# A change to a kernel

A Trainium2 kernel in raw Bass. Each change is traced through the code before it is run; then its result is given, and at the end why.

## The inputs

From the reference program:

~~~python
kernel_name = 'mk_decoder_postln_d1_seqx_r8_f72ed7'
~~~

The reference program's inputs, by name, type and shape:

~~~text
x: float32 [16, 64, 128]
ctx_1024: float32 [16, 64, 128]
L0_attn_W1: float32 [128, 384]
L0_attn_b1: float32 [384]
L0_attn_W2: float32 [128, 128]
L0_attn_b2: float32 [128]
L0_xattn_wq: float32 [128, 128]
L0_xattn_bq: float32 [128]
L0_xattn_wk: float32 [128, 128]
L0_xattn_bk: float32 [128]
L0_xattn_wv: float32 [128, 128]
L0_xattn_bv: float32 [128]
L0_xattn_wo: float32 [128, 128]
L0_xattn_bo: float32 [128]
L0_ffn_norm1_w: float32 [128]
L0_ffn_Wq: float32 [128, 128]
L0_ffn_Wk: float32 [128, 32]
L0_ffn_Wv: float32 [128, 32]
L0_ffn_Wo: float32 [128, 128]
L0_ffn_norm2_w: float32 [128]
L0_ffn_router_w: float32 [128, 8]
L0_ffn_router_b: float32 [8]
L0_ffn_W1: float32 [8, 128, 512]
L0_ffn_b1: float32 [8, 512]
L0_ffn_W2: float32 [8, 128, 512]
L0_ffn_b2: float32 [8, 512]
L0_ffn_W3: float32 [8, 512, 128]
L0_ffn_b3: float32 [8, 128]
~~~

## The kernel

This version passes the check below. Parts that the changes do not touch are left out, as marked.

~~~python
from contextlib import ExitStack
import numpy as np
import concourse.bass as bass
# ... lines 4 to 9 stand in the diff
P = 128
D = 128
S = 64
B = 16
NT = B * S // P
HD = 8
NP = 8
FF = 512
NE = 8
# ... lines 19 to 28 stand in the diff
        def sb(name, shape, dt=F32):
            return ctx.enter_context(nc.sbuf_tensor(name, shape, dt))
        def sem(name):
            return ctx.enter_context(nc.semaphore(name))
        bank = [ctx.enter_context(nc.psum_tensor(f"bank{i}", [P, 512], F32)) for i in range(8)]
        ps_score = [bank[0], bank[1]]
        ps_pt = [bank[2], bank[3]]
        ps_xt, ps_qkv, ps_o, ps_y = bank[4], bank[5], bank[6], bank[7]
        ps_v = ps_xt[:, 2 * P:3 * P]
        cst = sb("cst", [P, C_END])
        ident = cst[:, C_ID:C_ID + P]
        fold2 = cst[:, C_I2:C_I2 + S]
        mask_a = cst[:, C_MA:C_MA + 2]
        mask_p = cst[:, C_M8:C_M8 + NP]
# ... lines 43 to 55 stand in the diff
        w_q = sb("w_q", [P, 3, D])
        w_k = sb("w_k", [P, 3, D])
        w_v = sb("w_v", [P, 3, D])
# ... lines 59 to 66 left out
        q2 = sb("q2", [P, 3, 2, 2, S])
        kt = sb("kt", [P, 2, P])
        k2 = sb("k2", [P, 3, 2, NP, S])
        vbd = sb("vbd", [P, 4, 2, 4, 2, 17])
        s_sb = sb("s_sb", [P, 2, 512])
        p_sb = sb("p_sb", [P, 2, 512])
        pt_sb = sb("pt_sb", [P, 2, 512])
        smax = sb("smax", [P, 2, NP])
        rsum = sb("rsum", [P, 2, 2 * NP])
        o_sb = sb("o_sb", [P, 2, 2, NP, 2, HD])
        ot_sb = sb("ot_sb", [P, 2, P])
        res = sb("res", [P, 2, D])
        stats = sb("stats", [P, 2, 6])
# ... lines 80 to 85 stand in the diff
        w1 = sb("w1", [P, NE, FF])
        w2 = sb("w2", [P, NE, FF])
        w3 = sb("w3", [P, NE, 4, D])
        rw = sb("rw", [P, NE])
        rb = sb("rb", [P, NE])
        b_raw = sb("b_raw", [NE, 2 * FF + D])
# ... lines 92 to 114 stand in the diff
        in_ctx = sem("in_ctx")
        in_w = sem("in_w")
        in_wx = sem("in_wx")
        in_b = sem("in_b")
        in_w3rd = sem("in_w3rd")
        in_moe = sem("in_moe")
        in_brow = sem("in_brow")
        out_done = sem("out_done")
        c_base = sem("c_base")
# ... lines 124 to 126 left out
        c_zero = sem("c_zero")
        c_bqa = sem("c_bqa")
        c_rope = sem("c_rope")
# ... lines 130 to 135 stand in the diff
        pe_s = sem("pe_s")
        pe_pt = sem("pe_pt")
        pe_o = sem("pe_o")
# ... lines 139 to 153 left out
        d_res = sem("d_res")
        d_st = sem("d_st")
# ... lines 156 to 159 left out
        d_xm = sem("d_xm")
        g_k2 = sem("g_k2")
        g_rs = sem("g_rs")
# ... lines 163 to 182 stand in the diff
        def cnt_rs(n):
            return n + 1 if n < NT else (NT + 2 * (n - NT + 1) if n < 2 * NT else 3 * NT + (n - 2 * NT + 1))
        @block.sync
        def _(sp):
            tiles = "(t c) s e -> (c s) t e"
            sp.dma_start(x_tok[:, :, :], t_in["x"].rearrange(tiles, c=2)).then_inc(in_x, 16)
            sp.dma_start(w_raw[:, :], t_in["L0_attn_W1"]).then_inc(in_w, 16)
            sp.dma_start(w_o[:, 0, :], t_in["L0_attn_W2"]).then_inc(in_w, 16)
            b1 = t_in["L0_attn_b1"].rearrange("(h c d) -> c h d", c=3, d=HD)
            for c in range(3):
                sp.dma_start(bias_col[:, 0, c:c + 1], b1[c].rearrange("h (d u) -> h d u", u=1)).then_inc(in_b, 16)
            for c, n in enumerate(("bq", "bk", "bv")):
                sp.dma_start(bias_col[:, 1, c:c + 1],
                             t_in["L0_xattn_" + n].rearrange("(d u) -> d u", u=1)).then_inc(in_b, 16)
            sp.dma_start(c_tok[:, :, :], t_in["ctx_1024"].rearrange(tiles, c=2)).then_inc(in_ctx, 16)
            sp.dma_start(w1[:, :, :], t_in["L0_ffn_W1"].rearrange("e d f -> d e f")).then_inc(in_moe, 16)
            sp.dma_start(w2[:, :, :], t_in["L0_ffn_W2"].rearrange("e d f -> d e f")).then_inc(in_moe, 16)
            for e in range(NE):
                sp.dma_start(w3[:, e, :, :],
                             t_in["L0_ffn_W3"][e].rearrange("(c f) d -> f c d", f=P)).then_inc(in_moe, 16)
            sp.dma_start(rw[:, :], t_in["L0_ffn_router_w"]).then_inc(in_moe, 16)
            sp.dma_start(rb[:, :], t_in["L0_ffn_router_b"].rearrange("(a e) -> a e", a=1)
                         .to_broadcast([P, NE])).then_inc(in_moe, 16)
# ... lines 206 to 211 stand in the diff
            sp.wait_ge(out_done, 16 * NT)
        MOE_LOADS = 16 * (2 + NE + 2)
        @block.gpsimd
        def _(pool):
            g = nc.gpsimd
            g.memset(half_neg[:, :], -0.5).then_inc(c_half, 1)
# ... lines 218 to 223 left out
            pool.wait_ge(c_zero, 6)
            for s in range(3):
                for a in range(2):
                    g.tensor_tensor(bias_qa[:, s, a:a + 1], bias_col[:, s, 0:1], mask_a[:, a:a + 1],
                                    ALU.mult).then_inc(c_bqa, 1)
            def first_residual():
                pool.wait_ge(in_x, 16)
                pool.wait_ge(in_w3rd, 16 * 11)
                g.tensor_tensor(res_b[:, 0, :, :], x_tok[:, :, :],
                                bias_row[:, 0:1, :].to_broadcast([P, NT, D]), ALU.add).then_inc(c_resb, 1)
            def late_setup():
                g.tensor_tensor(rope_c[:, :], cst[:, C_COS:C_COS + D], w_norm[:, 0, :], ALU.mult).then_inc(c_rope, 1)
                g.tensor_tensor(rope_s[:, :], cst[:, C_SIN:C_SIN + D], w_norm[:, 0, :], ALU.mult).then_inc(c_rope, 1)
                for i, w in enumerate((w_k, w_v)):
                    g.tensor_copy(w[:, 2, :].rearrange("e (g r d) -> e g r d", r=4, d=HD),
                                  wkv_raw[:, i, :].rearrange("e (g u d) -> e g u d", u=1, d=HD)
# ... lines 240 to 252 stand in the diff
                    pool.wait_ge(pe_s, 2 * (n - 2))
                g.tensor_tensor(
                    k2[:, n % 3, :, :, :],
                    kt[:, n % 2, :].rearrange("c (b u k) -> c b u k", b=2, u=1).to_broadcast([P, 2, NP, S]),
                    mask_p.rearrange("c (v p u) -> c v p u", v=1, u=1).to_broadcast([P, 2, NP, S]),
                    ALU.mult).then_inc(g_k2, 1)
            links = [0]
            def link():
                links[0] += 1
                pool.wait_ge(g_rq, links[0])
            def row_scale(n):
                s, i = n // NT, n % 2
                r = rstd[:, i, :]
                if s < 2:
# ... lines 267 to 271 left out
                    g.tensor_scalar(r[:, 0:1], mv[:, i, 1:2], LN_EPS, None, ALU.add).then_inc(g_rq, 1)
                    link()
                    g.tensor_tensor(r[:, 1:2], r[:, 0:1], half_neg[:, :], ALU.pow).then_inc(g_rs, 1)
                    if s == 1:
                        pool.wait_ge(g_rs, cnt_rs(n) - 1)
                        g.tensor_tensor(r[:, 2:3], r[:, 1:2], r[:, 1:2], ALU.mult).then_inc(g_rq, 1)
                        link()
                        g.tensor_tensor(r[:, 2:3], r[:, 2:3], mv[:, i, 1:2], ALU.mult).then_inc(g_rq, 1)
                        link()
                        g.tensor_scalar(r[:, 2:3], r[:, 2:3], RMS_EPS, None, ALU.add).then_inc(g_rq, 1)
                        link()
                        g.tensor_tensor(r[:, 3:4], r[:, 2:3], half_neg[:, :], ALU.pow).then_inc(g_rs, 1)
                else:
                    pool.wait_ge(a_sq, n - 2 * NT + 1)
                    pool.wait_ge(d_ra, 2 * NT)
                    if n - 2 >= 2 * NT:
                        pool.wait_ge(d_xm, n - 2 - 2 * NT + 1)
                    g.tensor_scalar(r[:, 0:1], rstd_sum(n), 1.0 / D, RMS_EPS, ALU.mult, ALU.add).then_inc(g_rq, 1)
                    link()
                    g.tensor_tensor(r[:, 1:2], r[:, 0:1], half_neg[:, :], ALU.pow).then_inc(g_rs, 1)
            def add_bias(n):
# ... lines 293 to 298 stand in the diff
            for it in range(STEPS + 3):
                if it >= 3:
                    row_scale(it - 3)
                if it + 2 < STEPS:
                    expand_keys(it + 2)
                if it >= 4:
                    add_bias(it - 4)
                if it == 3:
                    late_setup()
# ... lines 308 to 318 stand in the diff
            def turn(o, i, idn):
                return mm(o, i, idn, start=True, stop=True, is_transpose=True)
            def turn_x(n):
# ... lines 322 to 332 left out
                src = (x_tok, x1, xr)[s]
                m = turn(ps_xt[:, 0:P], src[:, t, :], ident)
                if s == 1:
                    m = turn(ps_xt[:, P:2 * P], c_tok[:, t, :], ident)
                m.then_inc(pe_xt, 1)
            def project(n):
# ... lines 339 to 353 left out
                mm(ps_v, kv, w_v[:, s, :], start=True, stop=True).then_inc(pe_qkv, 1)
            def scores(n, b):
# ... lines 356 to 362 left out
                mm(ps_score[b][:, :], q2[:, i, b, :, :].rearrange("c a q -> c (a q)"),
                   k2[:, i, b, :, :].rearrange("c p k -> c (p k)"), start=False, stop=True).then_inc(pe_s, 1)
            def turn_p(n, b):
# ... lines 366 to 369 left out
                for j in range(4):
                    k = turn(ps_pt[b][:, j * P:(j + 1) * P], p_sb[:, b, j * P:(j + 1) * P], ident)
                k.then_inc(pe_pt, 1)
            def values(n, b):
# ... lines 374 to 379 left out
                for j in range(4):
                    c = b * 136 + j * 34
                    k = mm(ps_o[:, c:c + 34], pt_sb[:, b, j * P:(j + 1) * P],
                           vbd[:, i, b, j, :, :].rearrange("k p c -> k (p c)"), start=True, stop=True)
                k.then_inc(pe_o, 1)
            def turn_o(n):
                i = n % 2
                pe.wait_ge(d_o, 2 * (n + 1))
                if n >= 1:
                    pe.wait_ge(d_res, n)
                for b in range(2):
                    k = mm(ps_y[:, b * S:(b + 1) * S], o_sb[:, i, b, :, :, :].rearrange("q p a d -> q (p a d)"),
                           fold2, start=True, stop=True)
                k.then_inc(pe_ot, 1)
            def out_proj(n):
# ... lines 395 to 400 stand in the diff
            pe.wait_ge(in_wx, 64)
            for c in range(4):
                k = turn(ps_pt[0][:, c * P:(c + 1) * P], wx_raw[:, c, :], ident)
# ... lines 404 to 408 left out
            for it in range(STEPS + 2):
                if it < STEPS:
                    scores(it, 0)
                    scores(it, 1)
                if it + 2 < STEPS:
                    turn_x(it + 2)
                if 1 <= it <= STEPS:
                    turn_p(it - 1, 0)
                    turn_p(it - 1, 1)
                if it + 2 < STEPS:
                    project(it + 2)
                if 2 <= it:
                    turn_o(it - 2)
                if 1 <= it <= STEPS:
                    values(it - 1, 0)
# ... lines 424 to 475 stand in the diff
            act.dma_start(cst[:, :], consts).then_inc(in_cst, 16)
            for c, n in enumerate(("wq", "wk", "wv", "wo")):
                act.dma_start(wx_raw[:, c, :], t_in["L0_xattn_" + n]).then_inc(in_wx, 16)
            for r, n in ((bias_row[:, 0, :], "L0_attn_b2"), (bias_row[:, 1, :], "L0_xattn_bo"),
                         (w_norm[:, 0, :], "L0_ffn_norm1_w"), (w_norm[:, 1, :], "L0_ffn_norm2_w")):
                act.dma_start(r, t_in[n].rearrange("(a e) -> a e", a=1).to_broadcast([P, D])).then_inc(in_w3rd, 16)
# ... lines 482 to 485 left out
            act.dma_start(b_raw[:, 0:FF], t_in["L0_ffn_b1"]).then_inc(in_w3rd, 16)
            act.dma_start(b_raw[:, FF:2 * FF], t_in["L0_ffn_b2"]).then_inc(in_w3rd, 16)
            act.dma_start(b_raw[:, 2 * FF:], t_in["L0_ffn_b3"]).then_inc(in_w3rd, 16)
            def copy_xt(n):
# ... lines 490 to 493 left out
                A(xt[:, n % 2, 0:w, :].rearrange("c x t -> c (x t)"), ps_xt[:, 0:w * P], ACT.Copy).then_inc(a_xt, 1)
            def copy_qk(n):
# ... lines 496 to 503 left out
                A(kt[:, i, :], ps_qkv[:, P:2 * P], ACT.Identity, bias=bias_col[:, s, 1:2]).then_inc(a_k, 1)
# ... lines 505 to 507 left out
            def exponent(n, b):
# ... lines 509 to 512 left out
                A(p_sb[:, b, :], s_sb[:, b, :], ACT.Exp, scale=SCALE).then_inc(a_p, 1)
            def copy_pt(n, b):
# ... lines 515 to 518 left out
                A(pt_sb[:, b, :], ps_pt[b][:, :], ACT.Copy).then_inc(a_pt, 1)
            def copy_ot(n):
# ... lines 521 to 524 left out
                A(ot_sb[:, n % 2, :], ps_y[:, 0:P], ACT.Identity, bias=bias_col[:, s, 2:3]).then_inc(a_ot, 1)
            def square(n):
                t = n - 2 * NT
                act.wait_ge(d_res, n + 1)
# ... lines 529 to 532 left out
                A(sq[:, :], h3[:, t, :], ACT.Square, accum_out=mv[:, n % 2, 0:1]).then_inc(a_sq, 1)
# ... lines 534 to 537 left out
            for c, w in enumerate((w_q, w_k, w_v, w_o)):
                k = A(w[:, 1, :], ps_pt[0][:, c * P:(c + 1) * P], ACT.Copy)
# ... lines 540 to 542 left out
            for it in range(STEPS + 3):
                if it - 3 >= 2 * NT:
                    square(it - 3)
                if it + 2 < STEPS:
                    copy_xt(it + 2)
                if it < STEPS:
                    exponent(it, 0)
                if 1 <= it <= STEPS:
                    copy_pt(it - 1, 0)
                    copy_pt(it - 1, 1)
                if it < STEPS:
                    exponent(it, 1)
                if 2 <= it < STEPS + 2:
# ... lines 556 to 579 stand in the diff
            def row_max(n, b):
                m = 2 * n + b
                dve.wait_ge(pe_s, m + 1)
                if m >= 2:
                    dve.wait_ge(d_s, m - 1)
                v.tensor_reduce(smax[:, b, :], ps_score[b][:, :].rearrange("q (p k) -> q p k", k=S),
                                AX.X, ALU.max).then_inc(d_mx, 1)
            def minus_max(n, b):
# ... lines 588 to 591 left out
                v.tensor_tensor(s_sb[:, b, :].rearrange("q (p k) -> q p k", k=S),
                                ps_score[b][:, :].rearrange("q (p k) -> q p k", k=S),
                                smax[:, b, :].rearrange("q (p u) -> q p u", u=1).to_broadcast([P, NP, S]),
                                ALU.subtract).then_inc(d_s, 1)
            def copy_v(n):
                i = n % 4
                dve.wait_ge(pe_qkv, n + 1)
                if n == 0:
                    dve.wait_ge(c_zero, 6)
                if n >= 4:
                    dve.wait_ge(pe_o, 2 * (n - 3))
                for b in range(2):
                    for p2 in range(2):
                        v.tensor_copy(vbd[p2 * S:(p2 + 1) * S, i, b, :, p2, 0:16],
                                      ps_v[b * S:(b + 1) * S, :]
                                      .rearrange("k (j p c) -> k j p c", p=2, c=16)[:, :, p2, :]).then_inc(d_v, 1)
            def norm_o(n):
# ... lines 609 to 618 left out
                for a in range(2):
                    q = slice(a * S, (a + 1) * S)
                    v.tensor_tensor(o_sb[q, i, :, :, a, :], o[q, :, :, a * HD:(a + 1) * HD],
                                    rsum[q, i, :].rearrange("q (b p u) -> q b p u", b=2, u=1)
                                    .to_broadcast([S, 2, NP, HD]), ALU.mult).then_inc(d_o, 1)
            def add_res(n):
                s, t, i = n // NT, n % NT, n % 2
                dve.wait_ge(pe_y, n + 1)
                if s < 2:
# ... lines 628 to 630 left out
                    v.tensor_tensor(res[:, i, :], ps_y[:, P:2 * P], res_b[:, s, t, :], ALU.add).then_inc(d_res, 1)
                    dve.wait_ge(d_res, n + 1)
                    v.bn_stats(stats[:, i, :], res[:, i, :]).then_inc(d_st, 1)
                    dve.wait_ge(d_st, n + 1)
                    if n >= 2:
                        dve.wait_ge(g_rs, cnt_rs(n - 2))
                    v.bn_aggr(mv[:, i, :], stats[:, i, :]).then_inc(d_mv, 1)
                else:
                    dve.wait_ge(d_x, NT + t + 1)
                    v.tensor_tensor(h3[:, t, :], ps_y[:, P:2 * P], x2[:, t, :], ALU.add).then_inc(d_res, 1)
            def finish(n):
                s, t, i = n // NT, n % NT, n % 2
                dve.wait_ge(g_rs, cnt_rs(n))
                if s < 2:
                    v.tensor_scalar((x1, x2)[s][:, t, :], res[:, i, :], mv[:, i, 0:1], rstd[:, i, 1:2],
                                    ALU.subtract, ALU.mult).then_inc(d_x, 1)
                if s == 1:
# ... lines 648 to 652 left out
                    for r, w in ((rope_a, rope_c), (rope_b, rope_s)):
                        v.scalar_tensor_tensor(r[:, :], x2[:, t, :], rstd[:, i, 3:4], w[:, :],
                                               ALU.mult, ALU.mult).then_inc(d_ra, 1)
# ... lines 656 to 659 left out
                    v.tensor_tensor(xr[:, t, 0:half], ra[:, :, 0], rbb[:, :, 1], ALU.subtract).then_inc(d_xr, 1)
                    v.tensor_tensor(xr[:, t, half:D], rbb[:, :, 0], ra[:, :, 1], ALU.add).then_inc(d_xr, 1)
                if s == 2:
                    v.scalar_tensor_tensor(xm[:, t, :], h3[:, t, :], rstd[:, i, 1:2], w_norm[:, 1, :],
                                           ALU.mult, ALU.mult).then_inc(d_xm, 1)
            v.memset(vbd[:, :, :, :, :, :], 0.0).then_inc(c_zero, 1)
            v.memset(o_sb[:, :, :, :, :, :], 0.0).then_inc(c_zero, 1)
            dve.wait_ge(c_zero, 2)
            v.memset(vbd[0:S, :, :, :, 0, 16:17], 1.0).then_inc(c_zero, 1)
# ... lines 669 to 677 stand in the diff
                if 2 <= it < STEPS + 2:
                    norm_o(it - 2)
                if it >= 3:
                    add_res(it - 3)
                if it < STEPS:
# ... lines 683 to 686 left out
                if it + 2 < STEPS:
# ... lines 688 to 690 left out
            chain = [0]
            def link(ins):
# ... lines 693 to 699 stand in the diff
                return ap.rearrange("q (t u) -> q t u", u=1).to_broadcast(full)
            dve.wait_ge(in_moe, MOE_LOADS)
# ... lines 702 to 711 stand in the diff
                link(v.tensor_tensor(rt[:, 1, :, :], rt[:, 0, :, :], order, ALU.mult))
                link(v.tensor_reduce(rv[:, 7, :], rt[:, 1, :, :], AX.X, ALU.max))
                link(v.tensor_tensor(one_hot, rt[:, 1, :, :], bc(rv[:, 7, :]), ALU.is_equal))
            pick(lg, rv[:, 0, :], rt[:, 2, :, :])
            link(v.scalar_tensor_tensor(rt[:, 3, :, :], rt[:, 2, :, :], -3.0e38, lg, ALU.mult, ALU.add))
# ... lines 717 to 758 stand in the diff
    c[:, C_ID:C_ID + P] = np.eye(P)
    c[r, C_I2 + r % S] = 1
    q, k = r[:, None] % S, np.arange(512)[None, :] % S
    c[:, C_MASK:C_MASK + 512] = np.where(k <= q, 0.0, -1e30)
    half = P // 2
    theta = (np.float32(1.0) / np.float32(10000.0) ** (np.arange(half, dtype=np.float32) / np.float32(half)))
    ang = (r % S).astype(np.float32)[:, None] * theta[None, :].astype(np.float32)
    c[:, C_COS:C_COS + P] = np.repeat(np.cos(ang), 2, axis=1)
# ... lines 767 to 772 stand in the diff
    from concourse.bass_utils import run_bass_kernel_spmd
    nc = bacc.Bacc("TRN2", target_bir_lowering=False, num_devices=1)
    arrays, t_in = {}, {}
    for name, a in inputs.items():
        a = np.ascontiguousarray(a)
        arrays["in_" + name] = a
        t_in[name] = nc.dram_tensor("in_" + name, a.shape, mybir.dt.from_np(a.dtype), kind="ExternalInput").ap()
    arrays["in_consts"] = _consts()
    consts = nc.dram_tensor("in_consts", (P, C_END), F32, kind="ExternalInput").ap()
    out = nc.dram_tensor("out", (B, S, D), F32, kind="ExternalOutput").ap()
# ... lines 783 to 785 left out
~~~

## The check

Each version is built for the chip and then run in the instruction-level simulator with its race detector on. The run must end, and the outputs must be finite and agree with the reference within bounds. A version can fail by a data race, a semaphore race, a deadlock, NaN or inf, wrong values, a read of memory that it has not written, or a refusal by the build. The simulator fills memory that was never written with NaN and refuses most reads of bytes that still belong to an earlier tile.

## Change 1, to the kernel above

~~~diff
--- before.py
+++ after.py
@@ -4,6 +4,7 @@
 from concourse import mybir
 F32 = mybir.dt.float32
 BF16 = mybir.dt.bfloat16
+I32 = mybir.dt.int32
 ALU = mybir.AluOpType
 ACT = mybir.ActivationFunctionType
 AX = mybir.AxisListType
@@ -19,10 +20,27 @@
 SCALE = float(HD) ** -0.5
 STAGES = 3
 STEPS = STAGES * NT
-RT_EXP = 13
+RT_EXP = 12
 LN_EPS = 1e-5
 RMS_EPS = 1e-6
-C_ID, C_I2, C_MASK, C_COS, C_SIN, C_MA, C_M8, C_END = 0, 128, 192, 704, 832, 960, 962, 970
+NG = 26
+NJ = 24
+C_ID = 0
+C_I2 = C_ID + P
+C_MASK = C_I2 + S
+C_COS = C_MASK + 512
+C_SIN = C_COS + D
+C_MA = C_SIN + D
+C_M8 = C_MA + 2
+C_IOTA = C_M8 + NP
+C_TRI = C_IOTA + P
+C_J = C_TRI + P
+C_K = C_J + NG
+C_LT = C_K + NE
+C_P = C_LT + NE * NE
+C_T = C_P + 1
+C_ORD = C_T + 2 * NT
+C_END = C_ORD + NE
 def decoder_kernel(nc, t_in, consts, out):
     ctx = ExitStack()
     with ctx:
@@ -43,13 +61,13 @@
         ident_bf = sb("ident_bf", [P, P], BF16)
         mask_bf = sb("mask_bf", [P, 512], BF16)
         ones_bf = sb("ones_bf", [3, P], BF16)
-        x_tok = sb("x_tok", [P, NT, D])
-        c_tok = sb("c_tok", [P, NT, D])
+        early = sb("early", [P, 4, NT, D])
+        x_tok, c_tok, res_b = early[:, 0], early[:, 1], early[:, 2:4]
+        xg = early[:, :].rearrange("q a t e -> q (a t) e")
         x1 = sb("x1", [P, NT, D])
         x2 = sb("x2", [P, NT, D])
         xr = sb("xr", [P, NT, D])
         h3 = sb("h3", [P, NT, D])
-        res_b = sb("res_b", [P, 2, NT, D])
         w_raw = sb("w_raw", [P, 3 * D])
         wx_raw = sb("wx_raw", [P, 4, D])
         wkv_raw = sb("wkv_raw", [P, 2, 32])
@@ -80,6 +98,7 @@
         mv = sb("mv", [P, 2, 2])
         rstd = sb("rstd", [P, 2, 4])
         half_neg = sb("half_neg", [P, 1])
+        all_in = sb("all_in", [P, 1])
         rope_a = sb("rope_a", [P, D])
         rope_b = sb("rope_b", [P, D])
         sq = sb("sq", [P, D])
@@ -92,23 +111,44 @@
         b_hi = sb("b_hi", [NE, 2 * FF + D], BF16)
         b_mid = sb("b_mid", [NE, 2 * FF + D], BF16)
         b_lo = sb("b_lo", [NE, 2 * FF + D], BF16)
-        b_r1 = sb("b_r1", [NE, 2 * FF + D])
-        b_r2 = sb("b_r2", [NE, 2 * FF + D])
         b_row = sb("b_row", [3, NE, 2 * FF + D], BF16)
         xm = sb("xm", [P, NT, D])
         xmt = sb("xmt", [P, NT, D])
         logit = sb("logit", [P, NT, NE])
         rt = sb("rt", [P, 8, NT, NE])
         rv = sb("rv", [P, 8, NT])
-        comb = sb("comb", [P, NT, NE])
-        silu = sb("silu", [P, 2, FF])
-        hh = sb("hh", [P, 2, FF])
-        ht = sb("ht", [P, 2, FF])
-        acc = sb("acc", [P, NT, D])
+        sel = sb("sel", [P, NT, NE], BF16)
+        tri_bf = sb("tri_bf", [P, P], BF16)
+        iota_bf = sb("iota_bf", [P, P], BF16)
+        all1_bf = sb("all1_bf", [P, P], BF16)
+        over = sb("over", [P, NE, NE])
+        n_tiles = sb("n_tiles", [P, NE])
+        first = sb("first", [P, NE])
+        ex_f = sb("ex_f", [1, NJ, NE])
+        ex_n = sb("ex_n", [1, NJ])
+        ex_i = sb("ex_i", [1, NJ], I32)
+        last_i = sb("last_i", [1, 2], I32)
+        dest = sb("dest", [P, NT, NE])
+        slot_f = sb("slot_f", [P, 2, NT])
+        slot_i = sb("slot_i", [P, 2, NT], I32)
+        part_i = sb("part_i", [P, 2, 2 * NT], I32)
+        part_f = sb("part_f", [P, 2, 2 * NT])
+        lo_hot = sb("lo_hot", [P, 2 * NT, P], BF16)
+        hi_hot = sb("hi_hot", [P, 2 * NT, NG])
+        hi_p = sb("hi_p", [P, 2 * NT, NG], BF16)
+        hi_t = sb("hi_t", [P, 2 * NT, NG], BF16)
+        tok_i = sb("tok_i", [P, NG], I32)
+        xs = sb("xs", [P, 2, P])
+        xgt = sb("xgt", [P, 2, P])
+        silu, hh, ht = s_sb, p_sb, pt_sb
+        eo = sb("eo", [P, NJ, D])
+        yg = k2[:, :, :, :, :].rearrange("q s b p k -> q (s b p k)")[:, 0:2 * NT * D].rearrange(
+            "q (c e) -> q c e", e=D)
+        acc = xr
         fstats = sb("fstats", [P, NT, 6])
         fmv = sb("fmv", [P, NT, 2])
         frstd = sb("frstd", [P, NT, 2])
-        base = sb("base", [P, NT, D])
+        base = x2
         y_out = x1
         in_cst = sem("in_cst")
         in_x = sem("in_x")
@@ -130,6 +170,7 @@
         c_resb = sem("c_resb")
         c_bparts = sem("c_bparts")
         c_half = sem("c_half")
+        c_hot = sem("c_hot")
         pe_wx = sem("pe_wx")
         pe_xt = sem("pe_xt")
         pe_qkv = sem("pe_qkv")
@@ -163,20 +204,39 @@
         g_rq = sem("g_rq")
         d_fmv = sem("d_fmv")
         g_frs = sem("g_frs")
-        pe_xmt = sem("pe_xmt")
-        a_xmt = sem("a_xmt")
+        d_ord = sem("d_ord")
+        pe_rt_turn = sem("pe_rt_turn")
+        a_rt_copy = sem("a_rt_copy")
         pe_lg = sem("pe_lg")
         d_lg = sem("d_lg")
         d_rt = sem("d_rt")
         a_rt = sem("a_rt")
+        pe_rank = sem("pe_rank")
+        pe_tok = sem("pe_tok")
+        d_sel = sem("d_sel")
+        d_ex = sem("d_ex")
+        d_xs = sem("d_xs")
+        d_hot = sem("d_hot")
+        d_tok = sem("d_tok")
+        xm_out = sem("xm_out")
+        y_zero = sem("y_zero")
+        y_out_s = sem("y_out_s")
+        g_all = sem("g_all")
+        g_gather = sem("g_gather")
+        g_yg = [sem(f"g_yg{t}") for t in range(NT)]
+        pe_xgt = sem("pe_xgt")
+        a_xgt = sem("a_xgt")
         pe_h = sem("pe_h")
         a_silu = sem("a_silu")
         d_hh = sem("d_hh")
         pe_ht = sem("pe_ht")
         a_ht = sem("a_ht")
         pe_e = sem("pe_e")
+        d_eo = sem("d_eo")
         d_acc = sem("d_acc")
         d_fin = sem("d_fin")
+        xm_d = nc.dram_tensor("xm_scratch", (NT * P, D), F32, kind="Internal").ap()
+        y_d = nc.dram_tensor("y_scratch", (NJ * P, D), F32, kind="Internal").ap()
         block = ctx.enter_context(nc.Block())
         def rstd_sum(n):
             return mv[:, n % 2, 0:1]
@@ -206,6 +266,18 @@
             sp.wait_ge(c_bparts, 5)
             for k, part in enumerate((b_hi, b_mid, b_lo)):
                 sp.dma_start(b_row[k:k + 1, :, :], part[:, :]).then_inc(in_brow, 16)
+            sp.wait_ge(c_zero, 7)
+            sp.dma_start(y_d.rearrange("(a q) e -> q a e", q=P), eo[:, :, :]).then_inc(y_zero, 16)
+            for t in range(NT):
+                sp.wait_ge(d_xm, t + 1)
+                sp.dma_start(xm_d[t * P:(t + 1) * P, :], xm[:, t, :]).then_inc(xm_out, 16)
+            sp.wait_ge(y_zero, 16)
+            sp.wait_ge(d_ex, 1)
+            last = sp.value_load(last_i[0:1, 0:1], min_val=NT - 1, max_val=NJ // 2 - 1)
+            with sp.Fori(0, last + 1) as i:
+                sp.wait_ge(d_eo, 2 * i + 2)
+                sp.dma_start(y_d.rearrange("(a q) e -> q a e", q=P)[:, bass.ds(i * 2, 2), :],
+                             eo[:, bass.ds(i * 2, 2), :]).then_inc(y_out_s, 16)
             for t in range(NT):
                 sp.wait_ge(d_fin, t + 1)
                 sp.dma_start(out.rearrange(tiles, c=2)[:, t, :], y_out[:, t, :]).then_inc(out_done, 16)
@@ -240,13 +312,13 @@
                                   .to_broadcast([P, 4, 4, HD])).then_inc(c_wq, 1)
                 g.tensor_copy(b_hi[:, :], b_raw[:, :]).then_inc(c_bparts, 1)
                 pool.wait_ge(c_bparts, 1)
-                g.tensor_tensor(b_r1[:, :], b_raw[:, :], b_hi[:, :], ALU.subtract).then_inc(c_bparts, 1)
+                g.tensor_tensor(b_raw[:, :], b_raw[:, :], b_hi[:, :], ALU.subtract).then_inc(c_bparts, 1)
                 pool.wait_ge(c_bparts, 2)
-                g.tensor_copy(b_mid[:, :], b_r1[:, :]).then_inc(c_bparts, 1)
+                g.tensor_copy(b_mid[:, :], b_raw[:, :]).then_inc(c_bparts, 1)
                 pool.wait_ge(c_bparts, 3)
-                g.tensor_tensor(b_r2[:, :], b_r1[:, :], b_mid[:, :], ALU.subtract).then_inc(c_bparts, 1)
+                g.tensor_tensor(b_raw[:, :], b_raw[:, :], b_mid[:, :], ALU.subtract).then_inc(c_bparts, 1)
                 pool.wait_ge(c_bparts, 4)
-                g.tensor_copy(b_lo[:, :], b_r2[:, :]).then_inc(c_bparts, 1)
+                g.tensor_copy(b_lo[:, :], b_raw[:, :]).then_inc(c_bparts, 1)
             def expand_keys(n):
                 pool.wait_ge(a_k, n + 1)
                 if n >= 3:
@@ -293,6 +365,11 @@
                 if n < NT:
                     pool.wait_ge(d_x, n + 1)
                     g.tensor_tensor(res_b[:, 1, n, :], x1[:, n, :], bias_row[:, 1, :], ALU.add).then_inc(c_resb, 1)
+            def last_scale(t):
+                pool.wait_ge(d_fmv, t + 1)
+                g.tensor_scalar(frstd[:, t, 0:1], fmv[:, t, 1:2], LN_EPS, None, ALU.add).then_inc(g_frs, 1)
+                pool.wait_ge(g_frs, 2 * t + 1)
+                g.tensor_tensor(frstd[:, t, 1:2], frstd[:, t, 0:1], half_neg[:, :], ALU.pow).then_inc(g_frs, 1)
             expand_keys(0)
             expand_keys(1)
             first_residual()
@@ -308,11 +385,25 @@
             for t in range(NT):
                 pool.wait_ge(d_res, 2 * NT + t + 1)
                 g.tensor_tensor(base[:, t, :], h3[:, t, :], x2[:, t, :], ALU.add).then_inc(c_base, 1)
+            pool.wait_ge(xm_out, 16 * NT)
+            pool.wait_ge(d_tok, 1)
+            for j in range(NG):
+                pool.indirect_dma_start(xg[:, j, :], None, xm_d[:, :],
+                                        bass.IndirectOffsetOnAxis(ap=tok_i[:, j:j + 1], axis=0)).then_inc(g_gather, 16)
+                if j % 2 == 1:
+                    pool.wait_ge(g_gather, 16 * (j + 1))
+            last = pool.value_load(last_i[0:1, 0:1], min_val=NT - 1, max_val=NJ // 2 - 1)
+            pool.wait_ge(y_out_s, last * 16 + 16)
+            g.tensor_tensor(all_in[:, :], half_neg[:, :], half_neg[:, :], ALU.mult).then_inc(g_all, 1)
+            pool.wait_ge(g_all, 1)
             for t in range(NT):
-                pool.wait_ge(d_fmv, t + 1)
-                g.tensor_scalar(frstd[:, t, 0:1], fmv[:, t, 1:2], LN_EPS, None, ALU.add).then_inc(g_frs, 1)
-                pool.wait_ge(g_frs, 2 * t + 1)
-                g.tensor_tensor(frstd[:, t, 1:2], frstd[:, t, 0:1], half_neg[:, :], ALU.pow).then_inc(g_frs, 1)
+                for k in range(2):
+                    pool.indirect_dma_start(yg[:, 2 * t + k, :], None, y_d[:, :],
+                                            bass.IndirectOffsetOnAxis(ap=slot_i[:, k, t:t + 1], axis=0)).then_inc(g_yg[t], 16)
+                if t >= 2:
+                    last_scale(t - 2)
+            last_scale(NT - 2)
+            last_scale(NT - 1)
         @block.tensor
         def _(pe):
             mm = nc.tensor.matmul
@@ -395,6 +486,17 @@
                 s, i = n // NT, n % 2
                 pe.wait_ge(a_ot, n + 1)
                 mm(ps_y[:, P:2 * P], ot_sb[:, i, :], w_o[:, s, :], start=True, stop=True).then_inc(pe_y, 1)
+            def route_turn(h):
+                for t in range(4 * h, 4 * h + 4):
+                    pe.wait_ge(d_xm, t + 1)
+                    k = turn(ps_pt[h][:, (t % 4) * P:(t % 4 + 1) * P], xm[:, t, :], ident)
+                k.then_inc(pe_rt_turn, 1)
+            def route_logits(h):
+                pe.wait_ge(a_rt_copy, h + 1)
+                pe.wait_ge(in_moe, MOE_LOADS)
+                for t in range(4 * h, 4 * h + 4):
+                    k = mm(ps_qkv[:, t * NE:(t + 1) * NE], xmt[:, t, :], rw[:, :], start=True, stop=True)
+                k.then_inc(pe_lg, 1)
             pe.wait_ge(in_cst, 16)
             turn_x(0)
             project(0)
@@ -424,52 +526,96 @@
                     values(it - 1, 1)
                 if 2 <= it:
                     out_proj(it - 2)
+                if it == STEPS:
+                    route_turn(0)
+            route_turn(1)
+            route_logits(0)
+            route_logits(1)
+            ps_rank, ps_count, ps_tok = bank[6][:, 0:NT * NE], bank[6][:, NT * NE:NT * NE + NE], bank[7][:, 0:NG]
+            pe.wait_ge(d_sel, 1)
+            pe.wait_ge(c_hot, 3)
+            mm(ps_rank, tri_bf[:, :], sel[:, :, :].rearrange("q t e -> q (t e)"), start=True, stop=False)
+            for t in range(NT - 1):
+                u = NT - 1 - t
+                mm(bank[6][:, (t + 1) * NE:NT * NE], all1_bf[:, :],
+                   sel[:, t:t + 1, :].to_broadcast([P, u, NE]), start=False, stop=(t == NT - 2))
             for t in range(NT):
-                pe.wait_ge(d_xm, t + 1)
-                if t >= 1:
-                    pe.wait_ge(a_xmt, t)
-                turn(ps_xt[:, 0:P], xm[:, t, :], ident).then_inc(pe_xmt, 1)
-                pe.wait_ge(a_xmt, t + 1)
-                if t == 0:
-                    pe.wait_ge(in_moe, MOE_LOADS)
-                mm(ps_qkv[:, t * NE:(t + 1) * NE], xmt[:, t, :], rw[:, :], start=True, stop=True).then_inc(pe_lg, 1)
+                k = mm(ps_count, all1_bf[:, :], sel[:, t, :], start=(t == 0), stop=(t == NT - 1))
+            k.then_inc(pe_rank, 1)
+            pe.wait_ge(d_hot, 2)
+            for c in range(2 * NT):
+                pe.wait_ge(d_hot, 3 + c)
+                mm(ps_tok, lo_hot[:, c, :], hi_p[:, c, :], start=(c == 0), stop=False)
+                k = mm(ps_tok, lo_hot[:, c, :], hi_t[:, c, :], start=False, stop=(c == 2 * NT - 1))
+            k.then_inc(pe_tok, 1)
             ps_h1, ps_h2 = [bank[0], bank[2]], [bank[1], bank[3]]
-            ps_ht, ps_e = bank[4], [bank[5], bank[6]]
-            def up(i):
-                t, e = i // NE, i % NE
-                if i >= 2:
-                    pe.wait_ge(d_hh, i - 1)
+            ps_ht, ps_e, ps_xgt = bank[4], [bank[5], bank[6]], bank[7]
+            def turn_slots():
+                for u in range(2):
+                    k = turn(ps_xgt[:, u * P:(u + 1) * P], xs[:, u, :], ident)
+                k.then_inc(pe_xgt, 1)
+            def expert(j):
+                return pe.value_load(ex_i[0:1, bass.ds(j, 1)], min_val=0, max_val=NE - 1)
+            def up(u, e):
                 for dst, w, c in ((ps_h1, w1, 0), (ps_h2, w2, FF)):
-                    mm(dst[i % 2][:, :], ones_bf[:, :], b_row[:, e, c:c + FF], start=True, stop=False)
-                    k = mm(dst[i % 2][:, :], xmt[:, t, :], w[:, e, :], start=False, stop=True)
+                    mm(dst[u][:, :], xgt[:, u, :], w[:, bass.ds(e, 1), :].rearrange("d a f -> d (a f)"),
+                       start=True, stop=False)
+                    k = mm(dst[u][:, :], ones_bf[:, :],
+                           b_row[:, bass.ds(e, 1), c:c + FF].rearrange("d a f -> d (a f)"), start=False, stop=True)
                 k.then_inc(pe_h, 1)
-            def turn_h(i):
-                pe.wait_ge(d_hh, i + 1)
-                if i >= 1:
-                    pe.wait_ge(a_ht, i)
+            def turn_h(u):
                 for c in range(4):
-                    k = turn(ps_ht[:, c * P:(c + 1) * P], hh[:, i % 2, c * P:(c + 1) * P], ident)
+                    k = turn(ps_ht[:, c * P:(c + 1) * P], hh[:, u, c * P:(c + 1) * P], ident)
                 k.then_inc(pe_ht, 1)
-            def down(i):
-                e = i % NE
-                pe.wait_ge(a_ht, i + 1)
-                if i >= 2:
-                    pe.wait_ge(d_acc, i - 1)
-                dst = ps_e[i % 2][:, 0:D]
-                mm(dst, ones_bf[:, :], b_row[:, e, 2 * FF:2 * FF + D], start=True, stop=False)
+            def down(u, e):
+                dst = ps_e[u][:, 0:D]
                 for c in range(4):
-                    k = mm(dst, ht[:, i % 2, c * P:(c + 1) * P], w3[:, e, c, :], start=False, stop=(c == 3))
-                k.then_inc(pe_e, 1)
+                    mm(dst, ht[:, u, c * P:(c + 1) * P], w3[:, bass.ds(e, 1), c, :].rearrange("d a f -> d (a f)"),
+                       start=(c == 0), stop=False)
+                mm(dst, ones_bf[:, :], b_row[:, bass.ds(e, 1), 2 * FF:2 * FF + D].rearrange("d a f -> d (a f)"),
+                   start=False, stop=True).then_inc(pe_e, 1)
             pe.wait_ge(in_brow, 48)
-            pe.wait_ge(d_lg, 1)
-            N = NT * NE
-            for i in range(N + 2):
-                if i < N:
-                    up(i)
-                if 1 <= i <= N:
-                    turn_h(i - 1)
-                if i >= 2:
-                    down(i - 2)
+            pe.wait_ge(in_moe, MOE_LOADS)
+            pe.wait_ge(d_ex, 1)
+            pe.wait_ge(d_tok, 1)
+            ea, eb = expert(0), expert(1)
+            pe.wait_ge(d_xs, 1)
+            turn_slots()
+            pe.wait_ge(a_xgt, 1)
+            up(0, ea)
+            up(1, eb)
+            pe.wait_ge(d_hh, 1)
+            turn_h(0)
+            pe.wait_ge(d_xs, 2)
+            turn_slots()
+            pe.wait_ge(a_ht, 1)
+            down(0, ea)
+            last = pe.value_load(last_i[0:1, 0:1], min_val=NT - 1, max_val=NJ // 2 - 1)
+            with pe.Fori(0, last) as i:
+                ea, eb, before = expert(2 * i + 2), expert(2 * i + 3), expert(2 * i + 1)
+                pe.wait_ge(a_xgt, i + 2)
+                pe.wait_ge(d_hh, 2 * i + 1)
+                up(0, ea)
+                pe.wait_ge(d_hh, 2 * i + 2)
+                pe.wait_ge(a_ht, 2 * i + 1)
+                turn_h(1)
+                up(1, eb)
+                pe.wait_ge(d_hh, 2 * i + 3)
+                pe.wait_ge(a_ht, 2 * i + 2)
+                turn_h(0)
+                pe.wait_ge(d_xs, i + 3)
+                turn_slots()
+                pe.wait_ge(d_eo, 2 * i + 1)
+                down(1, before)
+                pe.wait_ge(a_ht, 2 * i + 3)
+                down(0, ea)
+            e_last = expert(2 * last + 1)
+            pe.wait_ge(d_hh, 2 * last + 2)
+            pe.wait_ge(a_ht, 2 * last + 1)
+            turn_h(1)
+            pe.wait_ge(a_ht, 2 * last + 2)
+            pe.wait_ge(d_eo, 2 * last)
+            down(1, e_last)
         @block.scalar
         def _(act):
             A = nc.scalar.activation
@@ -556,24 +702,45 @@
                     copy_ot(it - 2)
                 if it + 2 < STEPS:
                     copy_qk(it + 2)
-            act.wait_ge(d_res, STEPS)
-            for t in range(NT):
-                act.wait_ge(pe_xmt, t + 1)
-                A(xmt[:, t, :], ps_xt[:, 0:P], ACT.Copy).then_inc(a_xmt, 1)
+            for h in range(2):
+                act.wait_ge(pe_rt_turn, h + 1)
+                A(xmt[:, 4 * h:4 * h + 4, :].rearrange("c t q -> c (t q)"), ps_pt[h][:, :], ACT.Copy).then_inc(a_rt_copy, 1)
             act.wait_ge(d_rt, RT_EXP)
             A(rv[:, 3, :], rv[:, 2, :], ACT.Exp).then_inc(a_rt, 1)
-            N = NT * NE
-            for i in range(N + 1):
-                if i < N:
-                    act.wait_ge(pe_h, i + 1)
-                    if i >= 2:
-                        act.wait_ge(d_hh, i - 1)
-                    A(silu[:, i % 2, :], (bank[0], bank[2])[i % 2][:, :], ACT.Silu).then_inc(a_silu, 1)
-                if i >= 1:
-                    act.wait_ge(pe_ht, i)
-                    if i >= 3:
-                        act.wait_ge(pe_e, i - 2)
-                    A(ht[:, (i - 1) % 2, :], bank[4][:, :], ACT.Copy).then_inc(a_ht, 1)
+            ps_h1 = [bank[0], bank[2]]
+            def copy_slots():
+                A(xgt[:, :, :].rearrange("c u q -> c (u q)"), bank[7][:, 0:2 * P], ACT.Copy).then_inc(a_xgt, 1)
+            def gate(u):
+                A(silu[:, u, :], ps_h1[u][:, :], ACT.Silu).then_inc(a_silu, 1)
+            def copy_ht(u):
+                A(ht[:, u, :], bank[4][:, :], ACT.Copy).then_inc(a_ht, 1)
+            act.wait_ge(pe_xgt, 1)
+            copy_slots()
+            for u in range(2):
+                act.wait_ge(pe_h, u + 1)
+                gate(u)
+            act.wait_ge(pe_ht, 1)
+            copy_ht(0)
+            act.wait_ge(pe_xgt, 2)
+            copy_slots()
+            act.wait_ge(d_ex, 1)
+            last = act.value_load(last_i[0:1, 0:1], min_val=NT - 1, max_val=NJ // 2 - 1)
+            with act.Fori(0, last) as i:
+                act.wait_ge(pe_h, 2 * i + 3)
+                act.wait_ge(d_hh, 2 * i + 1)
+                gate(0)
+                act.wait_ge(pe_ht, 2 * i + 2)
+                act.wait_ge(d_eo, 2 * i + 1)
+                copy_ht(1)
+                act.wait_ge(pe_h, 2 * i + 4)
+                act.wait_ge(d_hh, 2 * i + 2)
+                gate(1)
+                act.wait_ge(pe_ht, 2 * i + 3)
+                copy_ht(0)
+                act.wait_ge(pe_xgt, i + 3)
+                copy_slots()
+            act.wait_ge(pe_ht, 2 * last + 2)
+            copy_ht(1)
         @block.vector
         def _(dve):
             v = nc.vector
@@ -669,9 +836,13 @@
             v.memset(vbd[S:P, :, :, :, 1, 16:17], 1.0).then_inc(c_zero, 1)
             v.memset(ones_bf[:, :], 1.0).then_inc(c_zero, 1)
             v.memset(bias_col[:, 2, :], 0.0).then_inc(c_zero, 1)
+            v.memset(eo[:, :, :], 0.0).then_inc(c_zero, 1)
+            v.memset(all1_bf[:, :], 1.0).then_inc(c_hot, 1)
             dve.wait_ge(in_cst, 16)
             v.tensor_copy(ident_bf[:, :], ident).then_inc(c_bf, 1)
             v.tensor_copy(mask_bf[:, :], cst[:, C_MASK:C_MASK + 512]).then_inc(c_bf, 1)
+            v.tensor_copy(tri_bf[:, :], cst[:, C_TRI:C_TRI + P]).then_inc(c_hot, 1)
+            v.tensor_copy(iota_bf[:, :], cst[:, C_IOTA:C_IOTA + P]).then_inc(c_hot, 1)
             copy_v(0)
             copy_v(1)
             for it in range(STEPS + 3):
@@ -693,7 +864,7 @@
                 chain[0] += 1
                 ins.then_inc(d_rt, 1)
                 dve.wait_ge(d_rt, chain[0])
-            dve.wait_ge(pe_lg, NT)
+            dve.wait_ge(pe_lg, 2)
             full = [P, NT, NE]
             lg = logit[:, :, :]
             def bc(ap):
@@ -702,10 +873,7 @@
             v.tensor_tensor(lg, ps_qkv[:, 0:NT * NE].rearrange("q (t e) -> q t e", e=NE), rb[:, :].rearrange("q (u e) -> q u e", u=1).to_broadcast(full),
                             ALU.add).then_inc(d_lg, 1)
             dve.wait_ge(d_lg, 1)
-            order = rt[:, 7, :, :]
-            for e in range(NE):
-                k = v.memset(rt[:, 7, :, e:e + 1], float(NE - e))
-            link(k)
+            order = cst[:, C_ORD:C_ORD + NE].rearrange("q (u e) -> q u e", u=1).to_broadcast(full)
             def pick(src, vmax, one_hot):
                 link(v.tensor_reduce(vmax, src, AX.X, ALU.max))
                 link(v.tensor_tensor(rt[:, 0, :, :], src, bc(vmax), ALU.is_equal))
@@ -717,42 +885,113 @@
             pick(rt[:, 3, :, :], rv[:, 1, :], rt[:, 4, :, :])
             link(v.tensor_tensor(rv[:, 2, :], rv[:, 1, :], rv[:, 0, :], ALU.subtract))
             assert chain[0] == RT_EXP, chain
+            v.tensor_tensor(sel[:, :, :], rt[:, 2, :, :], rt[:, 4, :, :], ALU.add).then_inc(d_sel, 1)
             dve.wait_ge(a_rt, 1)
             link(v.tensor_scalar(rv[:, 4, :], rv[:, 3, :], 1.0, None, ALU.add))
             link(v.reciprocal(rv[:, 5, :], rv[:, 4, :]))
             link(v.tensor_tensor(rv[:, 6, :], rv[:, 3, :], rv[:, 5, :], ALU.mult))
-            link(v.tensor_tensor(rt[:, 5, :, :], rt[:, 2, :, :], bc(rv[:, 5, :]), ALU.mult))
-            link(v.tensor_tensor(rt[:, 6, :, :], rt[:, 4, :, :], bc(rv[:, 6, :]), ALU.mult))
-            link(v.tensor_tensor(comb[:, :, :], rt[:, 5, :, :], rt[:, 6, :, :], ALU.add))
-            N = NT * NE
-            for i in range(N + 2):
-                if i < N:
-                    dve.wait_ge(a_silu, i + 1)
-                    if i >= 2:
-                        dve.wait_ge(pe_ht, i - 1)
-                    v.tensor_tensor(hh[:, i % 2, :], (bank[1], bank[3])[i % 2][:, :], silu[:, i % 2, :],
-                                    ALU.mult).then_inc(d_hh, 1)
-                if i >= 2:
-                    j = i - 2
-                    t, e = j // NE, j % NE
-                    dve.wait_ge(pe_e, j + 1)
-                    if j >= 1:
-                        dve.wait_ge(d_acc, j)
-                    src = base if e == 0 else acc
-                    if e == 0:
-                        dve.wait_ge(c_base, t + 1)
-                    v.scalar_tensor_tensor(acc[:, t, :], (bank[5], bank[6])[j % 2][:, 0:D], comb[:, t, e:e + 1],
-                                           src[:, t, :], ALU.mult, ALU.add).then_inc(d_acc, 1)
-            dve.wait_ge(d_acc, N)
-            for t in range(NT):
-                v.bn_stats(fstats[:, t, :], acc[:, t, :]).then_inc(d_st, 1)
-            for t in range(NT):
-                dve.wait_ge(d_st, 2 * NT + t + 1)
-                v.bn_aggr(fmv[:, t, :], fstats[:, t, :]).then_inc(d_fmv, 1)
-            for t in range(NT):
+            dve.wait_ge(pe_rank, 1)
+            sq8 = [P, NE, NE]
+            def rows(c, n):
+                return cst[:, c:c + n].rearrange("q (u e) -> q u e", u=1)
+            link(v.tensor_tensor(over[:, :, :],
+                                 bank[6][:, NT * NE:NT * NE + NE].rearrange("q (e u) -> q e u", u=1).to_broadcast(sq8),
+                                 rows(C_K, NE).to_broadcast(sq8), ALU.is_gt))
+            link(v.tensor_reduce(n_tiles[:, :], over[:, :, :], AX.X, ALU.add))
+            link(v.tensor_tensor(over[:, :, :], rows(C_LT, NE * NE).rearrange("q u (e f) -> q (u e) f", f=NE),
+                                 n_tiles[:, :].rearrange("q (u e) -> q u e", u=1).to_broadcast(sq8), ALU.mult))
+            link(v.tensor_reduce(first[:, :], over[:, :, :], AX.X, ALU.add))
+            link(v.scalar_tensor_tensor(dest[:, :, :], first[:, :].rearrange("q (u e) -> q u e", u=1).to_broadcast(full),
+                                        float(P), bank[6][:, 0:NT * NE].rearrange("q (t e) -> q t e", e=NE),
+                                        ALU.mult, ALU.add))
+            for k in range(2):
+                link(v.tensor_tensor(rt[:, k, :, :], rt[:, 2 + 2 * k, :, :], dest[:, :, :], ALU.mult))
+                link(v.tensor_reduce(slot_f[:, k, :], rt[:, k, :, :], AX.X, ALU.add))
+            sf = slot_f[:, :, :].rearrange("q k t -> q (k t)")
+            si = slot_i[:, :, :].rearrange("q k t -> q (k t)")
+            link(v.tensor_copy(si, sf))
+            link(v.tensor_scalar(part_i[:, 0, :], si, P - 1, None, ALU.bitwise_and))
+            link(v.tensor_scalar(part_i[:, 1, :], si, 7, None, ALU.logical_shift_right))
+            link(v.tensor_copy(part_f[:, :, :], part_i[:, :, :]))
+            hot = [P, 2 * NT, NG]
+            link(v.tensor_tensor(hi_hot[:, :, :], rows(C_J, NG).to_broadcast(hot),
+                                 part_f[:, 1, :].rearrange("q (c u) -> q c u", u=1).to_broadcast(hot), ALU.is_equal))
+            v.tensor_scalar(hi_p[:, :, :], hi_hot[:, :, :], cst[:, C_P:C_P + 1], None, ALU.mult).then_inc(d_hot, 1)
+            v.tensor_tensor(hi_t[:, :, :], hi_hot[:, :, :],
+                            cst[:, C_T:C_T + 2 * NT].rearrange("q (c u) -> q c u", u=1).to_broadcast(hot),
+                            ALU.mult).then_inc(d_hot, 1)
+            dve.wait_ge(c_hot, 3)
+            for c in range(2 * NT):
+                v.tensor_scalar(lo_hot[:, c, :], iota_bf[:, :], part_f[:, 0, c:c + 1], None,
+                                ALU.is_equal).then_inc(d_hot, 1)
+            ex = [1, NJ, NE]
+            link(v.tensor_tensor(ex_f[:, :, :], first[0:1, :].rearrange("q (u e) -> q u e", u=1).to_broadcast(ex),
+                                 cst[0:1, C_J:C_J + NJ].rearrange("q (j u) -> q j u", u=1).to_broadcast(ex), ALU.is_le))
+            link(v.tensor_reduce(ex_n[:, :], ex_f[:, :, :], AX.X, ALU.add))
+            link(v.tensor_scalar(ex_i[:, :], ex_n[:, :], -1.0, None, ALU.add))
+            link(v.scalar_tensor_tensor(last_i[:, 1:2], first[0:1, NE - 1:NE], -1.0, n_tiles[0:1, NE - 1:NE],
+                                        ALU.add, ALU.add))
+            v.tensor_scalar(last_i[:, 0:1], last_i[:, 1:2], 1, None, ALU.logical_shift_right).then_inc(d_ex, 1)
+            dve.wait_ge(pe_tok, 1)
+            v.tensor_copy(tok_i[:, :], bank[7][:, 0:NG]).then_inc(d_tok, 1)
+            ps_h2, ps_e = [bank[1], bank[3]], [bank[5], bank[6]]
+            def take_slots(j):
+                v.tensor_scalar(xs[:, :, :], xg[:, bass.ds(j, 2), :], 0.0, None, ALU.add).then_inc(d_xs, 1)
+            def hidden(u):
+                v.tensor_tensor(hh[:, u, :], ps_h2[u][:, :], silu[:, u, :], ALU.mult).then_inc(d_hh, 1)
+            def keep_out(u, j):
+                v.tensor_scalar(eo[:, bass.ds(j, 1), :].rearrange("q a e -> q (a e)"), ps_e[u][:, 0:D],
+                                0.0, None, ALU.add).then_inc(d_eo, 1)
+            dve.wait_ge(g_gather, 32)
+            take_slots(0)
+            for u in range(2):
+                dve.wait_ge(a_silu, u + 1)
+                hidden(u)
+            dve.wait_ge(g_gather, 64)
+            dve.wait_ge(pe_xgt, 1)
+            take_slots(2)
+            dve.wait_ge(pe_e, 1)
+            dve.wait_ge(y_zero, 16)
+            keep_out(0, 0)
+            dve.wait_ge(d_ex, 1)
+            last = dve.value_load(last_i[0:1, 0:1], min_val=NT - 1, max_val=NJ // 2 - 1)
+            with dve.Fori(0, last) as i:
+                dve.wait_ge(a_silu, 2 * i + 3)
+                dve.wait_ge(pe_ht, 2 * i + 1)
+                hidden(0)
+                dve.wait_ge(a_silu, 2 * i + 4)
+                dve.wait_ge(pe_ht, 2 * i + 2)
+                hidden(1)
+                dve.wait_ge(g_gather, 32 * i + 96)
+                dve.wait_ge(pe_xgt, i + 2)
+                take_slots(2 * i + 4)
+                dve.wait_ge(pe_e, 2 * i + 2)
+                keep_out(1, 2 * i + 1)
+                dve.wait_ge(pe_e, 2 * i + 3)
+                keep_out(0, 2 * i + 2)
+            dve.wait_ge(pe_e, 2 * last + 2)
+            keep_out(1, 2 * last + 1)
+            fin = [2 * NT]
+            def step(ins):
+                fin[0] += 1
+                ins.then_inc(d_st, 1)
+                dve.wait_ge(d_st, fin[0])
+            def normalise(t):
                 dve.wait_ge(g_frs, 2 * (t + 1))
                 v.tensor_scalar(y_out[:, t, :], acc[:, t, :], fmv[:, t, 0:1], frstd[:, t, 1:2],
                                 ALU.subtract, ALU.mult).then_inc(d_fin, 1)
+            dve.wait_ge(c_base, NT)
+            for t in range(NT):
+                dve.wait_ge(g_yg[t], 32)
+                step(v.scalar_tensor_tensor(acc[:, t, :], yg[:, 2 * t, :], rv[:, 5, t:t + 1], base[:, t, :],
+                                            ALU.mult, ALU.add))
+                step(v.scalar_tensor_tensor(acc[:, t, :], yg[:, 2 * t + 1, :], rv[:, 6, t:t + 1], acc[:, t, :],
+                                            ALU.mult, ALU.add))
+                step(v.bn_stats(fstats[:, t, :], acc[:, t, :]))
+                v.bn_aggr(fmv[:, t, :], fstats[:, t, :]).then_inc(d_fmv, 1)
+                if t >= 1:
+                    normalise(t - 1)
+            normalise(NT - 1)
 def _consts():
     c = np.zeros((P, C_END), np.float32)
     r = np.arange(P)
@@ -767,6 +1006,15 @@
     c[:, C_SIN:C_SIN + P] = np.repeat(np.sin(ang), 2, axis=1)
     c[r, C_MA + (r // HD) % 2] = 1
     c[r, C_M8 + r // (2 * HD)] = 1
+    c[:, C_IOTA:C_IOTA + P] = r
+    c[:, C_TRI:C_TRI + P] = r[:, None] < r[None, :]
+    c[:, C_J:C_J + NG] = np.arange(NG)
+    c[:, C_K:C_K + NE] = P * np.arange(NE)
+    e = np.arange(NE)
+    c[:, C_LT:C_LT + NE * NE] = (e[None, :] < e[:, None]).ravel()
+    c[:, C_P] = r
+    c[:, C_T:C_T + 2 * NT] = P * (np.arange(2 * NT) % NT)
+    c[:, C_ORD:C_ORD + NE] = NE - e
     return c
 def kernel(**inputs):
     import concourse.bacc as bacc
~~~

### Trace

1. Hunks in order.
- I32 added; RT_EXP 13 to 12; NG=26, NJ=24; constant columns extended to C_END.
- `early` [P,4,NT,D] holds x_tok, c_tok and res_b; `xg` views it as 32 slots.
- Routing tiles are added. `silu, hh, ht = s_sb, p_sb, pt_sb`, `yg` lies in k2, acc=xr, base=x2.
- New semaphores, and DRAM scratch xm_d and y_d.
- SP: zero y_d, store xm, runtime loop of eo stores.
- Pool: in-place b_raw, gathers into xg and yg, `last_scale`.
- PE: half-batch routing transposes in banks 2 and 3, logits in bank 5, rank in bank 6, token map in bank 7, expert loop.
- ACT and DVE: matching loops, then final norm.
- `_consts` fills the new columns.

2. RT_EXP. Each `pick` links five instructions; two picks give 10, plus the max-mask and the subtract gives 12. The removed `link(k)` accounts for 13 to 12, and the assert holds. `order` is now a cst view, ordered by `dve.wait_ge(in_cst, 16)`.

3. Space. Removed: b_r1 and b_r2 12288 B, silu/hh/ht 12288, acc and base 8192, comb 256, about 33 KB. Added: eo 12288, lo_hot 4096, hi tiles 3328, xs and xgt 2048, cst 1516, small ones under 4 KB. The total falls.

4. Does the aliasing of `early` lose live data? Slots 0..25 overwrite x_tok, c_tok and part of res_b. The gathers follow `pool.wait_ge(d_tok, 1)`, and d_tok is a DVE instruction after every add_res and after pe_tok, which PE issues after every turn_x. Pool's own first_residual is older, and its result was consumed through c_resb. Closed.

5. `base` over x2: the add waits `d_res, 2 * NT + t + 1`, which is the add_res that reads x2[:, t]. The rope readers are older on DVE. xr as acc: its last reader is turn_x for stage 2, well before. s_sb, p_sb and pt_sb have no attention readers left after d_ex.

6. In-place b_raw. b_hi copy gives 1; subtract waits 1 and gives 2; b_mid copy waits 2 and gives 3; second subtract waits 3; b_lo waits 4. Every write follows the earlier read.

7. c_zero. Six old memsets precede the new eo memset, so the waits at 2 and 6 keep their meaning; SP waits 7. `keep_out(0, 0)` follows `y_zero, 16`, so the zero source is not overwritten during its DMA.

8. Could `route_turn(0)` at it=24 deadlock? It waits d_xm 4, that is finish(19). add_res(19) is at DVE it=22, needing pe_y 20 from out_proj(19) at PE it=21; row_scale(19) is at Pool it=22. The line placing finish is left out, but its inputs precede PE it=24. Bank 2 held turn_p(23,0), read by copy_pt into pt_sb, which values(23,0) consumes earlier in that PE iteration; the exact wait is left out. Bank 3 is later still.

9. Logits: `a_rt_copy` h+1 precedes the matmuls in bank 5; DVE waits `pe_lg, 2`, matching one increment per half. in_moe is awaited.

10. Rank. tri is k<m, so the product counts earlier tokens; the seven further matmuls add tile t to tiles t+1..7. ps_count then starts in the same bank 6. The Trainium skill's PSUM page says first_mm clears bits and not data; the rank group is complete, so nothing is lost. All values are small integers from bf16 0/1.

11. Slot arithmetic. n_tiles counts k with count > 128k, the ceiling. 2048 assignments give 16 to 23 tiles. `last` is (total-1)>>1, 7 to 11, matching the bounds NT-1 and NJ/2-1. An empty expert shares `first` with its successor, and the is_le count picks the successor; padding tiles beyond the total pick expert 7, in range.

12. Token map. hi_p carries q up to 127, hi_t carries 128*(c%8) up to 896, both exact in bf16. Token = q+128t matches `xm_d[t * P:(t + 1) * P, :]`. Unused slots get token 0, a written row. d_hot: 2 for the hi parts, then 16; PE waits 2 and 3+c, up to 18.

13. New operands: `over` and `dest` each take one PSUM input (bank 6) and one SBUF input; `tok_i` copies one PSUM source into SBUF int32. The shifts and the and run on int32 tiles. Pool touches no PSUM.

14. Gathers: Pool waits after every pair, so DVE's 32, 64 and 32i+96 cannot be met by a later pair. With last=11, i=10 waits 416 = 16*26 and takes slots 24 and 25, which exist.

15. PE prologue. Bank 7 is rewritten after d_tok. up(0), up(1) give pe_h 1 and 2; turn_h(0) pe_ht 1; second turn_slots follows a_xgt 1; down(0) pe_e 1 in bank 5, whose logits were read before d_ex.

16. Loop at i=0. up(0) after a_xgt 2 and d_hh 1: bank 0 was consumed by gate(0) and bank 1 by hidden(0). turn_h(1) after a_ht 1; up(1) after d_hh 2. turn_h(0) needs d_hh 3 and a_ht 2. a_ht 2 needs d_eo 1, given in the DVE prologue. turn_slots needs d_xs 3, which follows hidden(1), which needs gate(1), which needs pe_h 4: already issued. down(1) gives pe_e 2, down(0) pe_e 3; DVE then keeps slots 1 and 2. No cycle.

17. Middle, i=5: hidden(0) waits pe_ht 11, the old turn_h(0); hidden(1) waits pe_ht 12. copy_ht(1) waits d_eo 11, so pe_e 11 and the earlier down(1) and down(0) are done with ht. copy_slots waits pe_xgt 8, after both ups. Bank 6 was last read at d_eo 10, covered by PE's wait for 11. Last, last=11: i=10 uses experts 22 and 23; the tail waits d_hh 24, a_ht 23, then a_ht 24 and d_eo 22. Counts agree.

18. Is Pool's `last` ordered? It waits d_tok, not d_ex; the d_ex writer is earlier on DVE, and the skill states that VectorE's queue is strict FIFO. The PSUM page adds that engine-attached updates fire on completion. PE, ACT, DVE and SP wait d_ex directly.

19. y path. SP at i waits d_eo 2i+2, so slots 2i and 2i+1 are written. Pool waits (last+1)*16, all increments, so a partial mixture cannot satisfy it. slot_i predates d_tok. yg uses 2048 of k2's 3072 elements, and the scores are long done.

20. Final norm. d_st starts at 16 from attention; `fin` starts there and each step waits its own count. last_scale(t-2) needs d_fmv t-1, whose gather was issued earlier; normalise(t-1) waits 2t. The pairs proceed without a cycle, with t=6 and 7 flushed after the loop. rv 5 weights the first choice and rv 6 the second.

21. Weighing. No definite fault remains. Riskiest are the runtime-indexed expert loop and the reuse of `early`, closed by `pe.wait_ge(d_eo, 2 * i + 1)` and `pool.wait_ge(d_tok, 1)`. Residual doubt concerns build acceptance of the runtime slices and broadcast matmul operand. The forecast is a pass.

Verdict before the run: it passes the check (chance of passing: 79 in 100).

### Result

The version passed the check.

## Why change 1 passed

A near version failed with a semaphore race:

~~~text
SemaphoreRace: DVE (I-4030) waits for semaphore $171 g_gather >= 66, which can be met by Pool (I-494) (incremented it to 80) and also by Pool (I-494) (incremented it to 80), Pool (I-497) (incremented it to 96), Pool (I-501) (incremented it to 112), Pool (I-504) (incremented it to 128), Pool (I-508) (incremented it to 144), Pool (I-511) (incremented it to 160), Pool (I-515) (incremented it to 176), Pool (I-518) (incremented it to 192), Pool (I-522) (incremented it to 208), Pool (I-525) (incremented it to 224), Pool (I-529) (incremented it to 240), Pool (I-532) (incremented it to 256), Pool (I-539) (incremented it to 288): on hardware the wait may pass after either.
~~~

From that version to this one:

~~~diff
--- before.py
+++ after.py
@@ -99,4 +99,5 @@
         rstd = sb("rstd", [P, 2, 4])
         half_neg = sb("half_neg", [P, 1])
+        all_in = sb("all_in", [P, 1])
         rope_a = sb("rope_a", [P, D])
         rope_b = sb("rope_b", [P, D])
@@ -221,4 +222,5 @@
         y_zero = sem("y_zero")
         y_out_s = sem("y_out_s")
+        g_all = sem("g_all")
         g_gather = sem("g_gather")
         g_yg = [sem(f"g_yg{t}") for t in range(NT)]
@@ -393,4 +395,6 @@
             last = pool.value_load(last_i[0:1, 0:1], min_val=NT - 1, max_val=NJ // 2 - 1)
             pool.wait_ge(y_out_s, last * 16 + 16)
+            g.tensor_tensor(all_in[:, :], half_neg[:, :], half_neg[:, :], ALU.mult).then_inc(g_all, 1)
+            pool.wait_ge(g_all, 1)
             for t in range(NT):
                 for k in range(2):
@@ -959,5 +963,5 @@
                 dve.wait_ge(pe_ht, 2 * i + 2)
                 hidden(1)
-                dve.wait_ge(g_gather, 32 * i + 66)
+                dve.wait_ge(g_gather, 32 * i + 96)
                 dve.wait_ge(pe_xgt, i + 2)
                 take_slots(2 * i + 4)
~~~

The place most easily broken is the count that guards `take_slots(2 * i + 4)` against the gathers into `xg`. Pool issues gathers in pairs and stops at `pool.wait_ge(g_gather, 16 * (j + 1))` for odd j, so the semaphore is complete at 32, 64, 96 and so on before the next pair starts. `dve.wait_ge(g_gather, 32 * i + 96)` asks exactly for such a full count: at i=0, 96 = 16*6, slots 0 to 5, and slots 4 and 5 are taken. At i=10 it is 416 = 16*26, all gathers.

The near version waited for `32 * i + 66`. At i=0 that is 66, which lies inside the third pair, between 64 and 96. The message names this wait and says that it can be met by the increment to 80 or by later ones. The rule is in the DMA skill page: only the full count means that all data landed, and two DMAs in flight on one semaphore can fill a partial count. At 66 neither slot 4 nor slot 5 need have landed.

The near diff also adds the `all_in` multiply and its `g_all` wait before the `yg` gathers. The message names neither, so what they prevent is not shown.

The trace in hindsight. The forecast was right. Step 14 decided it: pairs, and 32i+96 as a full pair count. Step 3 is false in "about 33 KB": with b_r1 and b_r2 as `[NE, 2 * FF + D]` fp32, 4608 B each, they free 9216 B, not "12288"; with silu, hh and ht 12288, acc and base 8192 and comb 256, the removals come to 29952 B. The additions that step 3 lists come to 23276 B, eo's 24*128*4 = 12288 B among them, and under 4 KB of small ones, so the total still falls. Step 19 closes the y path on the y_out_s count and passes over `all_in` and `g_all`, which it never examines. Step 8 rests partly on left-out lines for finish and copy_pt. The pass settles the step 21 doubt about the runtime slices and the broadcast matmul operand being accepted by the build and simulator; the chip is not run.

To carry over. Where several DMAs share a semaphore, check that each wait names the full 16-per-DMA count of a group and that every later increment is ordered after that group's increments or after the wait, and test the first and last loop trips.
